# A change to a kernel

A Trainium2 kernel in raw Bass. Each change is traced through the code before it is run; then its result is given, and at the end why.

## The inputs

The reference program's inputs, by name, type and shape:

~~~text
x: float32 [32, 128, 128]
ctx_1024: float32 [32, 77, 128]
mask_1x1xSxS2_fk1: float32 [1, 1, 128, 77]
L0_attn_w_qkv: float32 [128, 3072]
L0_attn_w_gates: float32 [128, 16]
L0_attn_w_out: float32 [1024, 128]
L0_xattn_wq: float32 [128, 128]
L0_xattn_bq: float32 [128]
L0_xattn_wk: float32 [128, 128]
L0_xattn_bk: float32 [128]
L0_xattn_wv: float32 [128, 128]
L0_xattn_bv: float32 [128]
L0_xattn_wo: float32 [128, 128]
L0_xattn_bo: float32 [128]
L0_ffn_Wr: float32 [128, 8]
L0_ffn_W1: float32 [8, 128, 512]
L0_ffn_b1: float32 [8, 512]
L0_ffn_W2: float32 [8, 512, 128]
L0_ffn_b2: float32 [8, 128]
~~~

## The kernel

This version passes the check below. Parts that the changes do not touch are left out, as marked.

~~~python
from contextlib import ExitStack
import concourse.bass as bass
from concourse import mybir
ALU = mybir.AluOpType
ACT = mybir.ActivationFunctionType
AX = mybir.AxisListType
F32 = mybir.dt.float32
BF16 = mybir.dt.bfloat16
I32 = mybir.dt.int32
P = 128
B = 32
H, DH = 16, 64
INNER = H * DH
NCH = INNER // P
SOFTCAP = 50.0
S2 = 77
XD = P // H
NE, FF = 8, 512
NFC = FF // P
REGION = B * P + P
NT = 40
NBUF = 8
AHEAD = 3
ROW = P + 4
PROB, TOKEN = P, P + 1
NOBODY = 8000.0
EPS = 1e-5
HEAD_W = DH + 1
def head_of(wave, k):
    return 8 * (wave // 2) + 2 * k + wave % 2
class Chain:
    def __init__(self, eng, sem, per):
        self.eng, self.sem, self.per = eng, sem, per
    def start(self, batch):
        self.base, self.k = batch * self.per, 0
    def mark(self, ins):
        self.k += 1
        ins.then_inc(self.sem, 1)
    def need(self):
        self.eng.wait_ge(self.sem, self.base + self.k)
    def link(self, ins):
        self.mark(ins)
        self.need()
    def end(self):
        assert self.k == self.per, (self.k, self.per)
def at_least(eng, sem, value):
    if not isinstance(value, int) or value > 0:
        eng.wait_ge(sem, value)
def has(n, low, high):
    return not isinstance(n, int) or low <= n <= high
# ... lines 51 to 63 left out
def decoder_layer(nc, x, xT, ctxT, mask, w_qkv, w_gates, w_out, wq, bq, wk, bk, wv, bv, wo, bo,
                  Wr, W1, b1, W2, b2, out):
    out_rows = out.rearrange("b s d -> (b s) d")
    scratch = nc.dram_tensor("scratch", [NE * REGION + P, ROW], F32, kind="Internal").ap()
    with ExitStack() as ctx:
        def sb(name, shape, dt=F32):
            return ctx.enter_context(nc.sbuf_tensor(name, shape, dt))
        def sem(name):
            return ctx.enter_context(nc.semaphore(name))
        ps = ctx.enter_context(nc.psum_tensor("ps", [P, 8, 512], F32))
# ... lines 74 to 78 left out
        bv_sb, bo_sb = sb("bv_sb", [S2, P]), sb("bo_sb", [P, P])
        wr_sb = sb("wr_sb", [P, NE])
        w1_sb = sb("w1_sb", [P, NE * FF])
        w2_sb = sb("w2_sb", [P, NE * NFC * P])
        mask_sb = sb("mask_sb", [P, S2])
        ident = sb("ident", [P, P])
        before = sb("before", [P, P])
        ones = sb("ones", [P, P])
# ... lines 87 to 102 left out
        rgate = sb("rgate", [P, 2, 4])
        attn = sb("attn", [P, INNER])
        attnT = sb("attnT", [P, NCH, P])
        y1 = sb("y1", [P, P])
        y2 = sb("y2", [P, P])
        bn = sb("bn", [P, 2, 6])
        mv = sb("mv", [P, 2, 2])
        var_eps = sb("var_eps", [P, 2])
        rstd = sb("rstd", [P, 2])
        x1 = [sb(f"x1_{u}", [P, P]) for u in range(2)]
        x1_bo = [sb(f"x1_bo{u}", [P, P]) for u in range(2)]
        x1T = sb("x1T", [P, P])
# ... lines 115 to 123 left out
        row = [sb(f"row{u}", [P, ROW]) for u in range(2)]
        x2T = sb("x2T", [P, P])
        r_max = sb("r_max", [P, 1])
        r_low = sb("r_low", [P, NE])
# ... lines 128 to 171 left out
        proj_ready, qk_kept, v_kept = sem("proj_ready"), sem("qk_kept"), sem("v_kept")
        scores_ready, tanh_done, exp_done, causal_done = (
            sem("scores_ready"), sem("tanh_done"), sem("exp_done"), sem("causal_done"))
        av_ready, attn_kept = sem("av_ready"), sem("attn_kept")
        attnT_ready, attnT_kept = sem("attnT_ready"), sem("attnT_kept")
        y_ready, y_kept = sem("y_ready"), sem("y_kept")
        gates_ready, gates_kept, gate_exp_done = sem("gates_ready"), sem("gates_kept"), sem("gate_exp_done")
        stats_done = [sem(f"stats{k}_done") for k in (1, 2)]
        rstd_done = [sem(f"rstd{k}_done") for k in (1, 2)]
        x1_done, x1_bo_done, x2_done = sem("x1_done"), sem("x1_bo_done"), sem("x2_done")
        x1T_ready, x1T_kept = sem("x1T_ready"), sem("x1T_kept")
        qkv1_ready, qkv1_kept = sem("qkv1_ready"), sem("qkv1_kept")
        xscores_ready, xscores_kept = sem("xscores_ready"), sem("xscores_kept")
        lowest_done, shifted, xexp_done = sem("lowest_done"), sem("shifted"), sem("xexp_done")
        xrec_done, xnorm_done = sem("xrec_done"), [sem(f"xnorm_done{k}") for k in range(2)]
        xpT_ready, xpT_kept, xpT_b_kept = sem("xpT_ready"), sem("xpT_kept"), sem("xpT_b_kept")
        xav_ready, xattnT_kept = sem("xav_ready"), sem("xattnT_kept")
        y2_ready, y2_kept = sem("y2_ready"), sem("y2_kept")
        x2T_ready, x2T_kept = sem("x2T_ready"), sem("x2T_kept")
        router_ready, router_kept, r_exp_done = sem("router_ready"), sem("router_kept"), sem("r_exp_done")
        one_hot_done, place_ready, place_kept = sem("one_hot_done"), sem("place_ready"), sem("place_kept")
        row_done = sem("row_done")
# ... lines 194 to 207 left out
        N_FIRST, N_OTHER, N_FFN = 3, 10, 2
        N_POOL_CONST = 21
        N_DVE_CONST = 5
# ... lines 211 to 213 left out
        def _(sp):
            def load_batch(i, u):
                b = 2 * i + u
                if not (isinstance(b, int) and b < 2):
                    at_least(sp, gates_ready, b - 1)
                sp.dma_start(xT_sb[u][:], xT[:, bass.ds(b * P, P)]).then_inc(xT_loaded[u], 16)
                at_least(sp, qkv1_ready, b - 1)
                sp.dma_start(ctx_sb[u][:], ctxT[:, bass.ds(b * S2, S2)]).then_inc(ctx_loaded[u], 16)
                if not (isinstance(b, int) and b < 2):
                    at_least(sp, y_kept, b - 1)
                sp.dma_start(x_sb[u][:], x[bass.ds(b * P, P), :]).then_inc(x_loaded[u], 16)
# ... lines 225 to 232 left out
            for dst, src in ((wq_sb, wq), (wk_sb, wk), (wv_sb, wv), (wo_sb, wo), (bq_sb, bq), (bk_sb, bk),
                             (wr_sb, Wr), (mask_sb, mask)):
                sp.dma_start(dst[:], src).then_inc(other_w, 16)
            sp.dma_start(bv_sb[:], bv.partition_broadcast(S2)).then_inc(other_w, 16)
# ... lines 237 to 261 left out
            def load_tile(jj, k):
                j = NBUF * jj + k
                start = sp.value_load(row_at[0:1, bass.ds(j, 1)], min_val=0, max_val=NE * REGION)
                at_least(sp, stats3_done, j + 1 - NBUF)
                sp.dma_start(trow[k][:], scratch[bass.ds(start, P), :]).then_inc(trow_loaded[k], 16)
# ... lines 267 to 274 left out
        def _(pool):
            def select(out_ap, in_ap, pattern, op, base=0, cm=0, fill=0.0):
                return pool.affine_select(out=out_ap, in_=in_ap, pattern=pattern, compare_op=op,
                                          fill=fill, base=base, channel_multiplier=cm)
            count = [0]
            def const(ins):
                ins.then_inc(pool_const, 1)
                count[0] += 1
            def settle():
                pool.wait_ge(pool_const, count[0])
            for t in (ones, ident, before, head_rows):
                const(pool.memset(t[:], 1.0))
            const(pool.memset(v_exp[:], 0.0))
            const(pool.memset(half_neg[:], -0.5))
            const(pool.iota(falling[:], [[-1, NE]], base=NE, channel_multiplier=0,
                            allow_small_or_imprecise_dtypes=True))
            const(pool.iota(region_of[:], [[REGION, NE]], base=0, channel_multiplier=0,
                            allow_small_or_imprecise_dtypes=True))
            const(pool.iota(tile_no[:], [[1, NT + 1], [0, NE]], base=0, channel_multiplier=0,
                            allow_small_or_imprecise_dtypes=True))
            const(pool.memset(nobody_row[:], 0.0))
            for u in range(2):
                const(pool.memset(v1[u][:, :, DH:HEAD_W], 1.0))
                const(pool.memset(row[u][:], 0.0))
            settle()
            const(select(ident[:], ident[:], [[-1, P]], ALU.is_equal, cm=1))
            const(select(before[:], before[:], [[1, P]], ALU.is_gt, cm=-1))
            const(select(head_rows[:], head_rows[:], [[-XD, H]], ALU.is_ge, cm=1))
            const(pool.memset(nobody_row[:, :, TOKEN], NOBODY))
            for u in range(2):
                const(pool.iota(row[u][:, TOKEN:TOKEN + 1], [[0, 1]], base=(u - 2) * P, channel_multiplier=1,
                                allow_small_or_imprecise_dtypes=True))
            settle()
            const(select(head_rows[:], head_rows[:], [[XD, H]], ALU.is_ge, base=XD - 1, cm=-1))
            assert count[0] == N_POOL_CONST
            settle()
            def take_wait():
                pool.sem_inc(pool_passed, 1)
            def step(i, u):
                n = 2 * i + u
                m, r = n - 1, n - 2
                def causal(g):
                    at_least(pool, exp_done, 4 * n + g + 1)
                    take_wait()
                    select(probs[g][:], probs[g][:], [[0, 4], [1, P]], ALU.is_ge, cm=-1).then_inc(causal_done, 1)
                def inverse_std(k, count):
                    at_least(pool, stats_done[k], count)
                    take_wait()
                    pool.tensor_scalar(var_eps[:, k:k + 1], mv[:, k, 1:2], EPS, None, ALU.add).then_inc(pool_ln[k], 1)
                    at_least(pool, pool_ln[k], count)
                    take_wait()
                    pool.tensor_tensor(rstd[:, k:k + 1], var_eps[:, k:k + 1], half_neg[:], ALU.pow).then_inc(
                        rstd_done[k], 1)
                if has(n, 1, B):
                    inverse_std(0, m + 1)
                    at_least(pool, x1_done, m + 1)
                    take_wait()
                    pool.tensor_tensor(x1_bo[1 - u][:], x1[1 - u][:], bo_sb[:], ALU.add).then_inc(x1_bo_done, 1)
                if has(n, 0, B - 1):
                    causal(0)
# ... lines 335 to 340 left out
                if has(n, 1, B):
                    at_least(pool, xrec_done, 2 * m + 1)
                    take_wait()
                    pool.tensor_tensor(logits[:, 0:H // 2, :], logits[:, 0:H // 2, :],
                                       xrec[:, 0:H // 2].unsqueeze(2).broadcast_to([P, H // 2, S2]),
                                       ALU.mult).then_inc(xnorm_done[0], 1)
                if has(n, 2, B + 1):
                    if isinstance(n, int) and n == B + 1:
# ... lines 349 to 356 left out
            def tile(jj, k):
                j = 4 * jj + k
                pool.wait_ge(stats3_done, j + 1)
                take_wait()
                pool.tensor_scalar(var3[:], mv3[k % 2][:, 1:2], EPS, None, ALU.add).then_inc(pool_3, 1)
                pool.wait_ge(pool_3, j + 1)
                take_wait()
                pool.tensor_tensor(rstd3[k % 2][:], var3[:], half_neg[:], ALU.pow).then_inc(rstd3_done, 1)
                pool.wait_ge(x3_done, j + 1)
                take_wait()
                pool.indirect_dma_start(out_rows, bass.IndirectOffsetOnAxis(tok_i[k][:, 0:1], 0), x3[k][:], None,
                                        bounds_check=B * P - 1, oob_is_err=False).then_inc(out_written[k], 16)
# ... lines 369 to 372 left out
        def _(act):
            def step(i, u):
                n = 2 * i + u
                m, r = n - 1, n - 2
                def capped(g):
                    at_least(act, scores_ready, 4 * n + g + 1)
                    nc.scalar.activation(probs[g][:], ps[:, g % 2, :].rearrange("p (h i) -> p h i", h=4), ACT.Tanh,
                                         scale=1.0 / (DH ** 0.5 * SOFTCAP)).then_inc(tanh_done, 1)
                def exped(g):
                    act.wait_ge(tanh_done, 4 * n + g + 1)
                    nc.scalar.activation(probs[g][:], probs[g][:], ACT.Exp, scale=SOFTCAP).then_inc(exp_done, 1)
# ... lines 384 to 395 left out
                def keep_v(half):
                    if has(n, -1, B - 2):
                        at_least(act, proj_ready, 6 * (n + 1) + 4 + 2 * half)
                        nc.scalar.copy(v1[1 - u][:, 8 * half:8 * half + 8, 0:DH],
                                       ps[:, 7, :].rearrange("p (h d) -> p h d", d=DH)).then_inc(v_kept, 1)
                if has(n, 1, B):
                    at_least(act, lowest_done, m + 1)
                    for h in range(H // 2):
                        if h == 3:
                            keep_v(0)
                        last = nc.scalar.activation(logits[:, h, :], logits[:, h, :], ACT.Exp,
                                                    bias=lowest[:, h:h + 1], scale=-1.0,
                                                    accum_out=xsum[:, h:h + 1])
                    last.then_inc(xexp_done, 1)
                else:
                    keep_v(0)
                keep_v(1)
                if has(n, 0, B - 1):
                    for k in range(2):
                        at_least(act, attnT_ready, 2 * n + k + 1)
                        nc.scalar.copy(attnT[:, 4 * k:4 * k + 4, :],
                                       ps[:, k, :].rearrange("p (c i) -> p c i", c=4)).then_inc(attnT_kept, 1)
                if has(n, 1, B):
                    at_least(act, shifted, m + 1)
                    nc.scalar.activation(logits[:, H // 2:H, :], logits[:, H // 2:H, :], ACT.Exp,
                                         scale=-1.0).then_inc(xexp_done, 1)
                    for g in range(2):
                        at_least(act, xpT_ready, 4 * m + g + 1)
                        nc.scalar.copy(xprobsT[:, 4 * g:4 * g + 4, :],
                                       ps[0:S2, 2 + g, :].rearrange("p (h i) -> p h i", h=4)).then_inc(xpT_kept, 1)
                if has(n, 2, B + 1):
                    at_least(act, one_hot_done, r + 1)
                    nc.scalar.activation(r_exp[:], r_low[:], ACT.Exp, accum_out=r_sum[:]).then_inc(r_exp_done, 1)
            act.wait_ge(pool_const, N_POOL_CONST)
            run_steps(act, step)
            def gelu(j, k):
                act.wait_ge(hid_ready, j + 1)
                nc.scalar.activation(hid[k % 2][:], ps[:, 2 + k % 2, :], ACT.Gelu).then_inc(gelu_done, 1)
            def keep_hidT(j, k):
                act.wait_ge(hidT_ready, j + 1)
                nc.scalar.copy(hidT[k % 2][:], ps[:, 4 + k % 2, :].rearrange("p (c i) -> p c i", c=NFC)).then_inc(
                    hidT_kept, 1)
            gelu(0, 0)
            for j in range(1, AHEAD):
                gelu(j, j)
                keep_hidT(j - 1, j - 1)
            def tiles(jj):
                for k in range(NBUF):
                    j = NBUF * jj + k
                    if has(j, 0, NT - 1 - AHEAD):
                        gelu(j + AHEAD, k + AHEAD)
                    if has(j, 0, NT - AHEAD):
                        keep_hidT(j + AHEAD - 1, k + AHEAD - 1)
            with act.Fori(0, NT // NBUF - 1) as jj:
                tiles(jj)
            tiles(NT // NBUF - 1)
        @block.vector
        def _(dve):
            S, X, R = Chain(dve, dve_s, 7), Chain(dve, dve_x, 2), Chain(dve, dve_r, 10)
            T = Chain(dve, dve_t, 10 + 12)
            def step(i, u):
                n = 2 * i + u
                m, r = n - 1, n - 2
                has_s, has_x, has_r, has_p = (has(n, 0, B - 1), has(n, 1, B), has(n, 2, B + 1), has(n, -1, B - 2))
                S.start(n)
                X.start(m)
                R.start(r)
                def keep_qk(j):
                    if has_p:
                        at_least(dve, proj_ready, 6 * (n + 1) + (1, 2, 3, 5)[j])
                        bank, dst = (2, 3, 6, 6)[j], (qT, kT)[j // 2][1 - u]
                        dve.tensor_copy(dst[:, 4 * (j % 2):4 * (j % 2) + 4, :],
                                        ps[:, bank, :].rearrange("p (c t) -> p c t", c=4)).then_inc(qk_kept, 1)
                av_out = ps[:, 0:2, 0:4 * HEAD_W].rearrange("p g (k d) -> p g k d", d=HEAD_W)
                def over_sums(half):
                    at_least(dve, av_ready, 2 * n + half + 1)
                    S.mark(dve.reciprocal(rsum[:], av_out[:, :, :, DH]))
                def with_gates(half):
                    g = gate[:, 8 * half:8 * half + 8].rearrange("p (k g) -> p g k", g=2)
                    S.need()
                    S.mark(dve.tensor_tensor(rgate[:], rsum[:], g, ALU.mult))
                def normalise(half):
                    dst = attn[:, 512 * half:512 * half + 512].rearrange("p (k g d) -> p g k d", g=2, d=DH)
                    S.need()
                    dve.tensor_tensor(dst, av_out[:, :, :, 0:DH],
                                      rgate[:].unsqueeze(3).broadcast_to([P, 2, 4, DH]),
                                      ALU.mult).then_inc(attn_kept, 1)
                def masked(g):
                    at_least(dve, xscores_ready, 4 * m + g + 1)
                    dve.scalar_tensor_tensor(logits[:, 4 * g:4 * g + 4, :],
                                             ps[:, 2 + g, 0:4 * S2].rearrange("p (h k) -> p h k", h=4),
                                             -(XD ** -0.5), mask_sb[:].unsqueeze(1).broadcast_to([P, 4, S2]),
                                             ALU.mult, ALU.add).then_inc(xscores_kept, 1)
                def minimum(half):
                    heads = slice(8 * half, 8 * half + 8)
                    dve.wait_ge(xscores_kept, 4 * m + 2 * half + 2)
                    low = dve.tensor_reduce(lowest[:, heads], logits[:, heads, :], AX.X, ALU.min)
                    if half == 0:
                        low.then_inc(lowest_done, 1)
                    else:
                        X.mark(low)
                def shift():
                    heads = slice(H // 2, H)
                    X.need()
                    dve.tensor_tensor(logits[:, heads, :], logits[:, heads, :],
                                      lowest[:, heads].unsqueeze(2).broadcast_to([P, H // 2, S2]),
                                      ALU.subtract).then_inc(shifted, 1)
                def over_xsums(half):
                    heads = slice(8 * half, 8 * half + 8)
                    dve.wait_ge(xexp_done, 2 * m + half + 1)
                    if half == 1:
                        X.mark(dve.tensor_reduce(xsum[:, heads], logits[:, heads, :], AX.X, ALU.add))
                        X.need()
                    dve.reciprocal(xrec[:, heads], xsum[:, heads]).then_inc(xrec_done, 1)
                    if half == 1:
                        dve.wait_ge(xrec_done, 2 * m + 2)
                        dve.tensor_tensor(logits[:, heads, :], logits[:, heads, :],
                                          xrec[:, heads].unsqueeze(2).broadcast_to([P, H // 2, S2]),
                                          ALU.mult).then_inc(xnorm_done[1], 1)
                if has_x:
                    dve.wait_ge(rstd_done[0], m + 1)
                    dve.tensor_scalar(x1[1 - u][:], y1[:], mv[:, 0, 0:1], rstd[:, 0:1], ALU.subtract,
                                      ALU.mult).then_inc(x1_done, 1)
                if has_r:
                    for g in (2, 3):
                        at_least(dve, xpT_ready, 4 * r + g + 1)
                        dve.tensor_copy(xprobsT[:, 4 * g:4 * g + 4, :],
                                        ps[0:S2, 2 + g, :].rearrange("p (h i) -> p h i", h=4)).then_inc(xpT_b_kept, 1)
                keep_qk(0)
                keep_qk(1)
                if has_r:
                    at_least(dve, xav_ready, r + 1)
                    dve.tensor_copy(xattnT[:], ps[:, 6, 0:P]).then_inc(xattnT_kept, 1)
                    at_least(dve, y2_ready, r + 1)
                    dve.wait_ge(x1_bo_done, r + 1)
                    dve.tensor_tensor(y2[:], ps[:, 7, 0:P], x1_bo[u][:], ALU.add).then_inc(y2_kept, 1)
                if has_x:
                    at_least(dve, x1T_ready, m + 1)
                    dve.tensor_copy(x1T[:], ps[:, 4, 0:P]).then_inc(x1T_kept, 1)
                if has_r:
                    dve.wait_ge(y2_kept, r + 1)
                    R.link(dve.bn_stats(bn[:, 1, :], y2[:]))
                    dve.sem_inc(dve_passed, 1)
                    dve.bn_aggr(mv[:, 1, :], bn[:, 1, :]).then_inc(stats_done[1], 1)
                keep_qk(2)
                if has_s:
                    at_least(dve, gate_exp_done, n + 1)
                    S.mark(dve.tensor_scalar(gate_1[:], gate_e[:], 1.0, None, ALU.add))
                if has_x:
                    at_least(dve, qkv1_ready, m + 1)
                    dve.tensor_scalar(q1T[:], ps[:, 7, 0:P], bq_sb[:, 0:1], None, ALU.add)
                if has_s:
                    S.need()
                    S.mark(dve.reciprocal(gate[:], gate_1[:]))
                if has_x:
                    dve.scalar_tensor_tensor(k_exp[:], ps[:, 7, P:P + S2].unsqueeze(1).broadcast_to([P, 4, S2]),
                                             bk_sb[:, 0:1], in_group[:].unsqueeze(2).broadcast_to([P, 4, S2]),
                                             ALU.add, ALU.mult)
                    dve.tensor_tensor(v_diag, ps[0:S2, 7, 2 * P:3 * P].rearrange("p (c h d) -> p c h d", c=4, h=4),
                                      bv_sb[:, :].rearrange("p (c h d) -> p c h d", c=4, h=4),
                                      ALU.add).then_inc(qkv1_kept, 1)
                if has_r:
                    at_least(dve, rstd_done[1], r + 1)
                    at_least(dve, scattered[u], 16 * (i - 1))
                    dve.tensor_scalar(row[u][:, 0:P], y2[:], mv[:, 1, 0:1], rstd[:, 1:2], ALU.subtract,
                                      ALU.mult).then_inc(x2_done, 1)
                if has_s:
                    over_sums(0)
                    with_gates(0)
                    normalise(0)
                if has_x:
                    masked(0)
                    masked(1)
                    minimum(0)
                    masked(2)
                    masked(3)
                if has_s:
                    over_sums(1)
                    with_gates(1)
                    normalise(1)
                if has_x:
                    over_xsums(0)
                if has_r:
                    at_least(dve, x2T_ready, r + 1)
                    dve.tensor_copy(x2T[:], ps[:, 4, 0:P]).then_inc(x2T_kept, 1)
                if has_x:
                    minimum(1)
                if has_r:
                    at_least(dve, router_ready, r + 1)
                    lg = ps[:, 5, 0:NE]
                    R.mark(dve.tensor_reduce(r_max[:], lg, AX.X, ALU.max))
                if has_x:
                    shift()
                if has_r:
                    R.need()
                    R.mark(dve.tensor_scalar(r_low[:], lg, r_max[:, 0:1], None, ALU.subtract))
                    R.mark(dve.scalar_tensor_tensor(r_key[:], lg, r_max[:, 0:1], falling[:], ALU.is_equal, ALU.mult))
                keep_qk(3)
                if has_r:
                    R.need()
                    R.mark(dve.tensor_reduce(r_first[:], r_key[:], AX.X, ALU.max))
                if has_p:
                    at_least(dve, gates_ready, n + 2)
                    dve.tensor_copy(gate_z[:], ps[:, 3, 0:H]).then_inc(gates_kept, 1)
                if has_r:
                    R.need()
                    dve.tensor_scalar(one_hot_b[:], falling[:], r_first[:, 0:1], None, ALU.is_equal)
                    dve.tensor_scalar(one_hot[:], falling[:], r_first[:, 0:1], None,
                                      ALU.is_equal).then_inc(one_hot_done, 1)
                if has_x:
                    over_xsums(1)
                    X.end()
                if has_r:
                    at_least(dve, place_ready, r + 1)
                    R.mark(dve.tensor_tensor(r_at[:], ps[:, 5, P:P + NE], placed[:], ALU.add))
                    R.need()
                    dve.tensor_tensor(placed[:], ps[:, 5, P + NE:P + 2 * NE], placed[:], ALU.add).then_inc(place_kept, 1)
                    dve.wait_ge(one_hot_done, r + 1)
                    R.mark(dve.tensor_tensor(r_pos[:], r_at[:], one_hot[:], ALU.mult))
                    R.mark(dve.tensor_scalar(row[u][:, TOKEN:TOKEN + 1], row[u][:, TOKEN:TOKEN + 1], 2.0 * P, None,
                                             ALU.add))
                    R.need()
                    R.mark(dve.tensor_reduce(pos_f[:], r_pos[:], AX.X, ALU.add))
                    R.need()
                    R.mark(dve.tensor_copy(pos_i[u][:], pos_f[:]))
                    dve.wait_ge(r_exp_done, r + 1)
                    R.need()
                    dve.reciprocal(row[u][:, PROB:PROB + 1], r_sum[:]).then_inc(row_done, 1)
                if isinstance(n, int) and n == B:
                    dve.wait_ge(place_kept, r + 1)
                    dve.tensor_copy(tail_i[:], placed[:]).then_inc(tail_done, 1)
                if has_s:
                    at_least(dve, y_ready, n + 1)
                    dve.wait_ge(x_loaded[u], 16 * (i + 1))
                    dve.tensor_tensor(y1[:], ps[:, 6, 0:P], x_sb[u][:], ALU.add).then_inc(y_kept, 1)
                    dve.wait_ge(y_kept, n + 1)
                    S.link(dve.bn_stats(bn[:, 0, :], y1[:]))
                    dve.sem_inc(dve_passed, 1)
                    dve.bn_aggr(mv[:, 0, :], bn[:, 0, :]).then_inc(stats_done[0], 1)
                    S.end()
                if has_r:
                    R.end()
            def split_biases():
                dve.wait_ge(b_loaded, 32)
                for w in range(2):
                    T.link(dve.tensor_copy(b_part[w][0][:], b_in[w][:]))
                    T.link(dve.tensor_tensor(b_rest[w][:], b_in[w][:], b_part[w][0][:], ALU.subtract))
                    T.link(dve.tensor_copy(b_part[w][1][:], b_rest[w][:]))
                    T.link(dve.tensor_tensor(b_rest[w][:], b_rest[w][:], b_part[w][1][:], ALU.subtract))
                    T.link(dve.tensor_copy(b_part[w][2][:], b_rest[w][:]))
                dve.memset(ones_3[:], 1.0).then_inc(b_split, 1)
            v_diag = bass.AP(v_exp[:].tensor, v_exp[:].offset, [list(v_exp[:].ap[0]), [P, 4], [32 + XD, 4], [1, XD]])
            dve.wait_ge(pool_const, N_POOL_CONST)
            dve.tensor_reduce(in_group[:], head_rows[:, :].rearrange("p (g k) -> p k g", g=4), AX.X,
                              ALU.add).then_inc(dve_const, 1)
            dve.wait_ge(other_w, 16 * N_OTHER)
            dve.tensor_scalar(mask_sb[:], mask_sb[:], 1.0e9, None, ALU.mult).then_inc(dve_const, 1)
            dve.tensor_copy(before_b[:], before[:]).then_inc(dve_const, 1)
            dve.tensor_copy(ones_b[:], ones[:]).then_inc(dve_const, 1)
            dve.tensor_copy(placed[:], region_of[:]).then_inc(dve_const, 1)
            dve.wait_ge(dve_const, N_DVE_CONST)
            T.start(0)
            run_steps(dve, step, split_biases)
            dve.wait_ge(place_kept, B)
            T.link(dve.tensor_tensor(n_rows[:], placed[:], region_of[:], ALU.subtract))
            T.link(dve.tensor_scalar(n_tiles_i[:], n_rows[:], P - 1.0, None, ALU.add))
            T.link(dve.tensor_scalar(n_tiles_i[:], n_tiles_i[:], P.bit_length() - 1, None, ALU.logical_shift_right))
            T.link(dve.tensor_copy(n_tiles[:], n_tiles_i[:]))
            T.link(dve.tensor_tensor_scan(tile_end[:], ones[:, 0:NE], n_tiles[:], 0.0, ALU.mult, ALU.add))
            def over_tiles(t):
                return t[0:1, :].unsqueeze(1).broadcast_to([1, NT + 1, NE])
            T.link(dve.tensor_tensor(past[:], tile_no[:], over_tiles(tile_end), ALU.is_ge))
            T.link(dve.tensor_reduce(t_exp[:], past[:], AX.X, ALU.add))
            T.link(dve.tensor_tensor(past[:], past[:], over_tiles(n_tiles), ALU.mult))
            T.link(dve.tensor_reduce(t_start[:], past[:], AX.X, ALU.add))
            T.link(dve.tensor_tensor(t_row[:], tile_no[:, :, 0], t_start[:], ALU.subtract))
            T.link(dve.tensor_scalar(t_start[:], t_exp[:], float(REGION), None, ALU.mult))
            T.link(dve.scalar_tensor_tensor(t_row[:], t_row[:], float(P), t_start[:], ALU.mult, ALU.add))
            dve.tensor_scalar(row_at[:], t_row[:], float(NE * REGION), None, ALU.min).then_inc(table_done, 1)
            dve.tensor_scalar(exp_at[:], t_exp[:], NE - 1.0, None, ALU.min).then_inc(table_done, 1)
            T.end()
            def keep_xeT(j, k):
                dve.wait_ge(xeT_ready, j + 1)
                dve.tensor_copy(xeT[k % 2][:], ps[:, k % 2, 0:P]).then_inc(xeT_kept, 1)
            def residual(j, k, use):
                dve.wait_ge(y3_ready, j + 1)
                at_least(dve, x3_done, j - 1)
                dve.scalar_tensor_tensor(y3[k % 2][:], ps[:, 6 + k % 2, 0:P], trow[k][:, PROB:PROB + 1],
                                         trow[k][:, 0:P], ALU.mult, ALU.add).then_inc(y3_kept, 1)
                at_least(dve, out_written[k % 4], 16 * use)
                dve.tensor_copy(tok_i[k % 4][:], trow[k][:, TOKEN:TOKEN + 1])
                dve.wait_ge(y3_kept, j + 1)
                dve.bn_stats(bn3[:], y3[k % 2][:]).then_inc(dve_3, 1)
                dve.wait_ge(dve_3, j + 1)
                dve.sem_inc(dve_passed, 1)
                dve.bn_aggr(mv3[k % 2][:], bn3[:]).then_inc(stats3_done, 1)
            def norm3(j, k):
                dve.wait_ge(rstd3_done, j + 1)
                dve.tensor_scalar(x3[k % 4][:], y3[k % 2][:], mv3[k % 2][:, 0:1], rstd3[k % 2][:, 0:1],
                                  ALU.subtract, ALU.mult).then_inc(x3_done, 1)
            def tiles(jj):
                for k in range(NBUF):
                    j = NBUF * jj + k
                    if has(j, 0, NT - 1 - AHEAD):
                        keep_xeT(j + AHEAD, k + AHEAD)
                    residual(j, k, 2 * jj + k // 4)
                    if has(j, 1, NT):
                        norm3(j - 1, k - 1)
# ... lines 704 to 711 left out
        def _(pe):
            mm, tr = pe.matmul, pe.transpose
            def step(i, u):
                n = 2 * i + u
                m, r = n - 1, n - 2
                has_s, has_x, has_r, has_p = (has(n, 0, B - 1), has(n, 1, B), has(n, 2, B + 1), has(n, -1, B - 2))
                def scores(g):
                    if g == 0:
# ... lines 720 to 723 left out
                    for k in range(4):
                        for w in range(2):
                            h = head_of(g + w, k)
                            rows = slice(DH * (h % 2), DH * (h % 2) + DH)
                            last = mm(ps[:, w, k * P:(k + 1) * P], kT[u][rows, h // 2, :], qT[u][rows, h // 2, :],
                                      start=True, stop=True)
                            if k == 3:
                                last.then_inc(scores_ready, 1)
                def project(j, chunk=None):
                    if not has_p:
                        return
                    bank = (2, 3, 6, 7, 6, 7)[j]
                    xt = xT_sb[1 - u]
                    if j == 0:
                        pe.wait_ge(xT_loaded[1 - u], 16 * (i + u + 1))
                        at_least(pe, xpT_kept, 2 * (n - 2) + 1)
                    elif j == 1:
                        at_least(pe, gates_kept, n + 1)
                        at_least(pe, xpT_kept, 2 * (n - 2) + 2)
                    elif j == 2:
                        at_least(pe, y_kept, n)
                        at_least(pe, xattnT_kept, n - 1)
                    elif j == 4:
                        at_least(pe, qk_kept, 4 * (n + 1) + 3)
                    elif j == 5:
                        at_least(pe, v_kept, 2 * (n + 1) + 1)
                    for c in range(4) if chunk is None else (chunk,):
                        if j % 2 == 0 or j == 1:
                            part, half = (0, 0, 1, None, 1)[j], (0, 1, 0, None, 1)[j]
                            e = part * INNER + (4 * half + c) * P
                            last = mm(ps[:, bank, c * P:(c + 1) * P], wqkv_sb[:, e:e + P], xt[:], start=True, stop=True)
                        elif chunk is not None:
                            e = 2 * INNER + c * P
                            last = mm(ps[:, bank, c * P:(c + 1) * P], xt[:], wqkv_sb[:, e:e + P], start=True, stop=True)
                    if j == 5:
                        last = mm(ps[:, bank, :], xt[:], wqkv_sb[:, 2 * INNER + 512:3 * INNER], start=True, stop=True)
                    if chunk is None or chunk == 3:
                        last.then_inc(proj_ready, 1)
                def weigh(half):
                    if half == 0:
                        at_least(pe, tanh_done, 4 * n + 4)
                        at_least(pe, v_kept, 2 * (n + 1))
                    else:
                        at_least(pe, attn_kept, 2 * n + 1)
                    for w in range(2):
                        g = 2 * half + w
                        at_least(pe, causal_done, 4 * n + g + 1)
                        for k in range(4):
                            last = mm(ps[:, w, k * HEAD_W:(k + 1) * HEAD_W], probs[g][:, k, :],
                                      v1[u][:, head_of(g, k), :], start=True, stop=True)
                    last.then_inc(av_ready, 1)
                def project_out(half):
                    at_least(pe, attnT_kept, 2 * n + half + 1)
                    if has_p:
                        at_least(pe, qk_kept, 4 * (n + 2))
                    for c in range(4 * half, 4 * half + 4):
                        last = mm(ps[:, 6, 0:P], attnT[:, c, :], wout_sb[:, c, :], start=(c == 0),
                                  stop=(c == NCH - 1))
                    if half:
                        last.then_inc(y_ready, 1)
                def transpose_probs(half, b):
                    at_least(pe, xnorm_done[half], b + 1)
                    for g in (2 * half, 2 * half + 1):
                        at_least(pe, xscores_kept, 4 * b + g + 1)
                        for k in range(4):
                            last = tr(ps[0:S2, 2 + g, k * P:(k + 1) * P], logits[:, 4 * g + k, :], ident[:])
                        last.then_inc(xpT_ready, 1)
                if has_s:
                    if isinstance(n, int) and n < 2:
                        pe.wait_ge(v_kept, 2 * (n + 1))
                    scores(0)
                if has_r:
                    at_least(pe, x2T_kept, r)
                    at_least(pe, place_kept, r)
                    transpose_probs(1, r)
                project(0)
                project(1)
                if has_r:
                    at_least(pe, xpT_kept, 2 * (r + 1))
                    at_least(pe, xpT_b_kept, 2 * (r + 1))
                    at_least(pe, y_kept, min(n, B))
                    for k in range(4):
                        for c in range(4):
                            last = mm(ps[32 * c:32 * c + 32, 6, 0:P], v_exp[:, 4 * c + k, :],
                                      xprobsT[:, 4 * c + k, :], start=(k == 0), stop=(k == 3))
                    last.then_inc(xav_ready, 1)
                if has_s:
                    scores(2)
                if has_r:
                    at_least(pe, v_kept, 2 * min(n + 1, B))
                    at_least(pe, xattnT_kept, r + 1)
                    mm(ps[:, 7, 0:P], xattnT[:], wo_sb[:], start=True, stop=True).then_inc(y2_ready, 1)
                if has_x:
                    at_least(pe, xpT_b_kept, 2 * (n - 2) + 1)
                    at_least(pe, x1_done, m + 1)
                    tr(ps[:, 4, 0:P], x1[1 - u][:], ident[:]).then_inc(x1T_ready, 1)
                project(2)
                if has_x:
                    at_least(pe, y2_kept, n - 1)
                    at_least(pe, x1T_kept, m + 1)
                    at_least(pe, ctx_loaded[1 - u], 16 * (i + u))
                    mm(ps[:, 7, 0:P], wq_sb[:], x1T[:], start=True, stop=True)
                    mm(ps[:, 7, P:P + S2], wk_sb[:], ctx_sb[1 - u][:], start=True, stop=True)
                    mm(ps[0:S2, 7, 2 * P:3 * P], ctx_sb[1 - u][:], wv_sb[:], start=True,
                       stop=True).then_inc(qkv1_ready, 1)
                if has_s:
                    weigh(0)
                if has_x:
                    at_least(pe, qkv1_kept, m + 1)
                for g in range(4):
                    if has_x:
                        if has_p and g < 2:
                            at_least(pe, qk_kept, 4 * (n + 1) + g + 1)
                        elif g == 0:
                            at_least(pe, xpT_kept, 2 * (n - 2) + 1)
                        elif g == 1:
                            at_least(pe, xpT_kept, 2 * (n - 2) + 2)
                            at_least(pe, gates_kept, B)
                        rows = slice(32 * g, 32 * g + 32)
                        mm(ps[:, 2 + g, 0:4 * S2], q1T[rows, :], k_exp[rows, :, :].rearrange("p h k -> p (h k)"),
                           start=True, stop=True).then_inc(xscores_ready, 1)
                    project(3, g)
                if has_s:
                    weigh(1)
                if has_r:
                    at_least(pe, x2_done, r + 1)
                    at_least(pe, xpT_b_kept, 2 * (r + 1))
                    if has_x:
                        at_least(pe, xscores_kept, 4 * m + 3)
                    tr(ps[:, 4, 0:P], row[u][:, 0:P], ident[:]).then_inc(x2T_ready, 1)
                project(4)
                if has_r:
                    at_least(pe, x2T_kept, r + 1)
                    if has_x:
                        at_least(pe, xscores_kept, 4 * m + 4)
                    mm(ps[:, 5, 0:NE], x2T[:], wr_sb[:], start=True, stop=True).then_inc(router_ready, 1)
                project(5)
                if has_p:
                    if has_x:
                        at_least(pe, xscores_kept, 4 * m + 2)
                    else:
                        at_least(pe, qk_kept, 4 * (n + 1) + 2)
                    mm(ps[:, 3, 0:H], xT_sb[1 - u][:], wg_sb[:], start=True, stop=True).then_inc(gates_ready, 1)
                if has_s:
                    at_least(pe, attn_kept, 2 * n + 2)
                    for w in range(2):
                        for c in range(4):
                            last = tr(ps[:, w, c * P:(c + 1) * P], attn[:, (4 * w + c) * P:(4 * w + c + 1) * P],
                                      ident[:])
                        last.then_inc(attnT_ready, 1)
                    project_out(0)
                if has_x:
                    if has_p:
                        at_least(pe, gates_kept, n + 2)
                    transpose_probs(0, m)
                if has_r:
                    at_least(pe, one_hot_done, r + 1)
                    mm(ps[:, 5, P:P + NE], before_b[:], one_hot_b[:], start=True, stop=True)
                    mm(ps[:, 5, P + NE:P + 2 * NE], ones_b[:], one_hot_b[:], start=True,
                       stop=True).then_inc(place_ready, 1)
                if has_s:
                    project_out(1)
            pe.wait_ge(first_w, 16 * N_FIRST)
            pe.wait_ge(pool_const, N_POOL_CONST)
            pe.wait_ge(dve_const, N_DVE_CONST)
            pe.wait_ge(other_w, 16 * N_OTHER)
            run_steps(pe, step)
            def T(j, k, jj):
                pe.wait_ge(trow_loaded[k % NBUF], 16 * (jj + k // NBUF + 1))
                at_least(pe, xeT_kept, j - 1)
                tr(ps[:, k % 2, 0:P], trow[k % NBUF][:, 0:P], ident[:]).then_inc(xeT_ready, 1)
            def hidden(j, k, e):
                pe.wait_ge(xeT_kept, j + 1)
                at_least(pe, gelu_done, j - 1)
                mm(ps[:, 2 + k % 2, :], ones_3[:], b1_3[:, bass.ds(e * FF, FF)], start=True, stop=False)
                mm(ps[:, 2 + k % 2, :], xeT[k % 2][:], w1_sb[:, bass.ds(e * FF, FF)], start=False,
                   stop=True).then_inc(hid_ready, 1)
            def hidden_T(j, k):
                pe.wait_ge(gelu_done, j + 1)
                at_least(pe, hidT_kept, j - 1)
                for c in range(NFC):
                    last = tr(ps[:, 4 + k % 2, c * P:(c + 1) * P], hid[k % 2][:, c * P:(c + 1) * P], ident[:])
                last.then_inc(hidT_ready, 1)
            def output(j, k, e):
                pe.wait_ge(hidT_kept, j + 1)
                at_least(pe, y3_kept, j - 1)
                mm(ps[:, 6 + k % 2, 0:P], ones_3[:], b2_3[:, bass.ds(e * P, P)], start=True, stop=False)
                for c in range(NFC):
                    last = mm(ps[:, 6 + k % 2, 0:P], hidT[k % 2][:, c, :], w2_sb[:, bass.ds(e * FF + c * P, P)],
                              start=False, stop=(c == NFC - 1))
                last.then_inc(y3_ready, 1)
            def expert(j):
                return pe.value_load(exp_at[0:1, bass.ds(j, 1)], min_val=0, max_val=NE - 1)
            pe.wait_ge(ffn_w, 16 * N_FFN)
            pe.wait_ge(b_placed, 16 * 6)
            pe.wait_ge(table_done, 2)
            T(0, 0, 0)
            T(1, 1, 0)
            hidden(0, 0, expert(0))
            T(2, 2, 0)
            hidden(1, 1, expert(1))
            hidden_T(0, 0)
            hidden(2, 2, expert(2))
            hidden_T(1, 1)
            def tiles(jj):
                chosen = {0: expert(NBUF * jj)}
                for k in range(NBUF):
                    j = NBUF * jj + k
                    more = has(j, 0, NT - 1 - AHEAD)
                    if more:
                        T(j + AHEAD, k + AHEAD, jj)
                    output(j, k, chosen[k])
                    if more:
                        chosen[k + AHEAD] = expert(j + AHEAD)
                        hidden(j + AHEAD, k + AHEAD, chosen[k + AHEAD])
                    if k + 1 < AHEAD:
                        chosen[k + 1] = expert(j + 1)
                    if has(j, 0, NT - AHEAD):
                        hidden_T(j + AHEAD - 1, k + AHEAD - 1)
            tiles(0)
            with pe.Fori(1, NT // NBUF - 1) as jj:
                tiles(jj)
            tiles(NT // NBUF - 1)
_OUT = (B, P, P)
def kernel(x, ctx_1024, mask_1x1xSxS2_fk1, L0_attn_w_qkv, L0_attn_w_gates, L0_attn_w_out,
           L0_xattn_wq, L0_xattn_bq, L0_xattn_wk, L0_xattn_bk, L0_xattn_wv, L0_xattn_bv, L0_xattn_wo, L0_xattn_bo,
           L0_ffn_Wr, L0_ffn_W1, L0_ffn_b1, L0_ffn_W2, L0_ffn_b2):
    import numpy as np
    import concourse.bacc as bacc
    from concourse.bass_utils import run_bass_kernel_spmd
    x = np.asarray(x)
    ctx = np.asarray(ctx_1024)
    arrays = {
        "x": x.reshape(B * P, P),
        "xT": x.transpose(2, 0, 1).reshape(P, B * P),
        "ctxT": ctx.transpose(2, 0, 1).reshape(P, B * S2),
        "mask": np.asarray(mask_1x1xSxS2_fk1).reshape(P, S2),
        "w_qkv": L0_attn_w_qkv, "w_gates": L0_attn_w_gates, "w_out": L0_attn_w_out,
        "wq": L0_xattn_wq, "bq": np.asarray(L0_xattn_bq).reshape(P, 1),
        "wk": L0_xattn_wk, "bk": np.asarray(L0_xattn_bk).reshape(P, 1),
        "wv": L0_xattn_wv, "bv": L0_xattn_bv, "wo": L0_xattn_wo, "bo": L0_xattn_bo,
        "Wr": L0_ffn_Wr, "W1": L0_ffn_W1, "b1": L0_ffn_b1, "W2": L0_ffn_W2, "b2": L0_ffn_b2,
    }
    nc = bacc.Bacc("TRN2", target_bir_lowering=False, num_devices=1)
    args, ins = [], {}
    for name, a in arrays.items():
        a = np.ascontiguousarray(a)
        ins[f"in_{name}"] = a
        args.append(nc.dram_tensor(f"in_{name}", a.shape, mybir.dt.from_np(a.dtype), kind="ExternalInput").ap())
    out = nc.dram_tensor("out", _OUT, F32, kind="ExternalOutput").ap()
# ... lines 974 to 977 left out
~~~

## The check

Each version is built for the chip and then run in the instruction-level simulator with its race detector on. The run must end, and the outputs must be finite and agree with the reference within bounds. A version can fail by a data race, a semaphore race, a deadlock, NaN or inf, wrong values, a read of memory that it has not written, or a refusal by the build. The simulator fills memory that was never written with NaN and refuses most reads of bytes that still belong to an earlier tile. The race detector takes semaphore waits and drains, with what follows from them, as order. Queue order serves between TensorE's matmuls and transposes, except in the row-tile case below; on another engine it does not order a compute instruction's write after an earlier compute instruction's read, whatever the distance. It also counts as data races, when nothing orders them, two engines on one PSUM bank and 32-partition quadrant, reads included; two matmuls from different row tiles of one tiling mode into one bank and quadrant; and two Pool instructions in which different Q7 cores both read or both write the same 16 partitions, the cores being counted from each operand's start partition. A wait on an engine's compute instruction covers its earlier compute instructions. Most reads of SBUF or PSUM bytes last written under another tensor's name are refused, padding included.

## Change 1, to the kernel above

~~~diff
--- before.py
+++ after.py
@@ -512,15 +512,15 @@
                         dve.tensor_tensor(logits[:, heads, :], logits[:, heads, :],
                                           xrec[:, heads].unsqueeze(2).broadcast_to([P, H // 2, S2]),
                                           ALU.mult).then_inc(xnorm_done[1], 1)
-                if has_x:
-                    dve.wait_ge(rstd_done[0], m + 1)
-                    dve.tensor_scalar(x1[1 - u][:], y1[:], mv[:, 0, 0:1], rstd[:, 0:1], ALU.subtract,
-                                      ALU.mult).then_inc(x1_done, 1)
                 if has_r:
                     for g in (2, 3):
                         at_least(dve, xpT_ready, 4 * r + g + 1)
                         dve.tensor_copy(xprobsT[:, 4 * g:4 * g + 4, :],
                                         ps[0:S2, 2 + g, :].rearrange("p (h i) -> p h i", h=4)).then_inc(xpT_b_kept, 1)
+                if has_x:
+                    dve.wait_ge(rstd_done[0], m + 1)
+                    dve.tensor_scalar(x1[1 - u][:], y1[:], mv[:, 0, 0:1], rstd[:, 0:1], ALU.subtract,
+                                      ALU.mult).then_inc(x1_done, 1)
                 keep_qk(0)
                 keep_qk(1)
                 if has_r:
@@ -569,17 +569,16 @@
                     minimum(0)
                     masked(2)
                     masked(3)
+                    minimum(1)
                 if has_s:
                     over_sums(1)
                     with_gates(1)
                     normalise(1)
-                if has_x:
-                    over_xsums(0)
                 if has_r:
                     at_least(dve, x2T_ready, r + 1)
                     dve.tensor_copy(x2T[:], ps[:, 4, 0:P]).then_inc(x2T_kept, 1)
                 if has_x:
-                    minimum(1)
+                    over_xsums(0)
                 if has_r:
                     at_least(dve, router_ready, r + 1)
                     lg = ps[:, 5, 0:NE]
@@ -852,12 +851,6 @@
                         at_least(pe, xscores_kept, 4 * m + 3)
                     tr(ps[:, 4, 0:P], row[u][:, 0:P], ident[:]).then_inc(x2T_ready, 1)
                 project(4)
-                if has_r:
-                    at_least(pe, x2T_kept, r + 1)
-                    if has_x:
-                        at_least(pe, xscores_kept, 4 * m + 4)
-                    mm(ps[:, 5, 0:NE], x2T[:], wr_sb[:], start=True, stop=True).then_inc(router_ready, 1)
-                project(5)
                 if has_p:
                     if has_x:
                         at_least(pe, xscores_kept, 4 * m + 2)
@@ -871,6 +864,13 @@
                             last = tr(ps[:, w, c * P:(c + 1) * P], attn[:, (4 * w + c) * P:(4 * w + c + 1) * P],
                                       ident[:])
                         last.then_inc(attnT_ready, 1)
+                if has_r:
+                    at_least(pe, x2T_kept, r + 1)
+                    if has_x:
+                        at_least(pe, xscores_kept, 4 * m + 4)
+                    mm(ps[:, 5, 0:NE], x2T[:], wr_sb[:], start=True, stop=True).then_inc(router_ready, 1)
+                project(5)
+                if has_s:
                     project_out(0)
                 if has_x:
                     if has_p:
~~~

### Trace

1. The hunks, in order.
 - DVE: the x1 write (y1, mv, rstd, x1_done) moves behind the two xprobsT copies (banks 4 and 5, xpT_b_kept).
 - DVE: `minimum(1)` (logits and lowest, heads 8..15, X mark) moves ahead of `over_sums(1)`. `over_xsums(0)` (xsum, xrec, xrec_done) moves behind the x2T copy.
 - PE: the router matmul (bank 5, router_ready) and `project(5)` (bank 7, xT_sb[1-u], proj_ready) leave their place ahead of the gates matmul (bank 3, gates_ready).
 - PE: both are re-inserted behind the attn transposes (banks 0 and 1) and ahead of `project_out(0)`.

2. Can the later x1 block a cycle? The copies wait `xpT_ready, 4 * r + g + 1` from `transpose_probs(1, r)`, which PE issues before its first x1_done wait. That call needs xnorm_done[1] of the previous step. The printed waits contain no dependency back on x1.

3. Chain X: `minimum(1)` marks k=1, `shift` needs k=1, and `over_xsums(1)` marks k=2, equal to per=2. The order of marks holds. `minimum(1)` waits `xscores_kept, 4 * m + 4`, which covers earlier DVE work, including the last read of lowest. ACT concurrently touches heads 0..7 only. xrec_done still rises as 2m+1, then 2m+2.

4. Does the later `over_xsums(0)` close a cycle? PE reaches the x2T transpose after `weigh(1)`, without needing xrec_done. Its first need for it is `transpose_probs(0, m)` through Pool, placed later. ACT's xexp_done needs `keep_v(0)`, hence proj_ready 6(n+1)+4 from `project(3)`, which is earlier on PE. No cycle.

5. PE progress at n=5: the transposes need attn_kept 12 from `normalise(1)`, which DVE issues before x2T and router_ready. ACT executes `keep_v(1)` before its attnT copies, so `project(5)` must precede `project_out(0)`; it does. `project(5)` waits v_kept 13 from `keep_v(0)`. At n=31 has_p is false and `project(5)` returns at once. At n=33 only the r part runs.

6. PSUM: the gates matmul lost the preceding wait xscores_kept 4m+4, but bank 3 was read by `masked(1)`, covered by its own 4m+2. With has_x false, qk_kept 4(n+1)+2 covers `keep_qk(1)`. Bank 5 keeps both router waits. Bank 7 keeps the v_kept wait. Banks 0 and 1 keep attn_kept 2n+2.

7. Which signal frees xT_sb? SP has `at_least(sp, gates_ready, b - 1)` followed by the DMA into xT_sb[u]. The gates matmul of batch b-2 raises gates_ready to b-1. In the old order it was the last reader of that buffer; now `project(5)` of batch b-2 reads `xt = xT_sb[1 - u]` after it. Does anything else order the DMA after that read?

8. Middle trip, b=10: `load_batch` for b=9 earlier waited `y_kept, b - 1` = 8 before its x_sb load. y_kept 8 comes from step n=7, after y_ready 8 from `project_out(1)`, behind that step's `project(5)` of batch 8. The SP wait closes this case. For b=3, the load of b=2 waited y_kept 1, behind step 0's `project(5)`; also closed.

9. First reuse, b=2 into xT_sb[0]: a `load_batch` for b=1 would be exempt through `isinstance(b, int) and b < 2`, and its qkv1_ready argument would be 0. So only gates_ready 1 remains. At n=-1, u=1, PE issues projects 0 to 4, then the gates matmul on xT_sb[0] with `.then_inc(gates_ready, 1)`, skips the s and r parts, then waits v_kept 1 and issues `project(5)`, reading xT_sb[0]. The SP DMA for b=2 can start as soon as gates_ready is 1. Neither v_kept nor proj_ready is waited on by SP in the printed lines.

10. Could an earlier completion cover it? The gates increment covers only earlier PE work, and `project(5)` is later. DMA and TensorE are independent apart from semaphores, as the Trainium skill's architecture page says of unsynchronised access. The read and write hit the same 128x128 bytes. SP's lines around the calls are partly left out; what is printed shows no closing wait.

11. Weighing: every other moved access closes by a named wait, and no cycle appeared. The batch 2 xT load against `project(5)` of batch 0 lacks order on any schedule by happens-before, so the detector should report a data race. The residual doubt is an unseen SP wait between the loads of batches 1 and 2.

Verdict before the run: it fails with a data race (chance of passing: 12 in 100).

### Result

The version failed with a data race.

~~~text
RaceCondition: Single-core race (core 0)
WRITE(xT_sb0) without proper synchronization with prior op READ(xT_sb0) which is PE instruction #22, but this WRITE is only synchronized with PE instructions through #21. The current op is SDMA packets on HWDGE queue of SP (qSPDynamicHW) engines 0,1,2,3,4,5,6,7,8,9,10,11,12,13,14,15 (#23 on engine 0).
Prior Instruction I-2941 :  PE Matmult wait:S[v_kept]>=1 out=[dt.float32@ps_set+3584:[[4096, 128], [1, 512]]] in=[dt.float32@wqkv_sb_set+2560:[[3072, 128], [1, 512]], dt.float32@xT_sb0_set:[[128, 128], [1, 128]]] start_tensor_calc=True stop_tensor_calc=True tile_size=(128, 128) tile_position=(0, 0)  update:S[proj_ready]++1
Current Instruction I-89 :  SP DMACopy out=[dt.float32@xT_sb0_set:[[128, 128], [1, 128]], R64[SP_bcreg0_lo:SP_bcreg0_hi]] in=[dt.float32@in_xT_set:R[SP_tmp_87][[4096, 128], [1, 128]], R64[SP_bcreg0_lo:SP_bcreg0_hi]] queue=qSPDynamicHW mode=Copy oob_is_err=True cce_op=AluOpType.bypass single_packet=False ant_dge_precooked=True  update:S[xT_loaded0]+=16
~~~

## Trying a fix

Step 9 found it: PE instruction #22 in the message is `project(5)` of batch 0 (wait v_kept>=1), and gates_ready 1 covers PE only through #21. I-89 writes xT_sb0 for batch 2. SP must await the last reader, whose proj_ready count is 6 * (b - 1).

~~~diff
--- before.py
+++ after.py
@@ -216,5 +216,5 @@
                 b = 2 * i + u
                 if not (isinstance(b, int) and b < 2):
-                    at_least(sp, gates_ready, b - 1)
+                    at_least(sp, proj_ready, 6 * (b - 1))
                 sp.dma_start(xT_sb[u][:], xT[:, bass.ds(b * P, P)]).then_inc(xT_loaded[u], 16)
                 at_least(sp, qkv1_ready, b - 1)
~~~

Each batch raises proj_ready six times, `project(5)` last, so batch b-2 ends at 6 * (b - 1): 6 for b=2. The gates matmul is earlier on PE and remains covered. That `project(5)` runs in step b-3 and needs no load of batch b, so no printed cycle arises. A left-out SP line relying on gates_ready, or a second fault among the other moved lines, is the remaining risk; their printed waits appear to hold. Chance of passing: 88 in 100.

The patched version passed the check.

The run confirms that the wait on `proj_ready` removes the reported race and that no other fault shows in the check; the patched version was not run on a chip. It cures the fault. The gates matmul stays covered, being earlier on PE. All moves of the change stay. The wait for `project(5)` is the order that was missing. That matmul now stands behind the attn transposes and the router matmul on PE, so the wait on its count covers these too where the step has them, although they do not read `xT_sb`. No hunk was tested alone.

## Why change 1 failed

The deciding rule is the check's: a wait on an engine's compute instruction covers that instruction and the engine's earlier compute instructions. In the kernel before the change, `project(5)` stood ahead of the gates matmul, so the wait on the gates increment covered both readers.

On a chip the DMA could overwrite `xT_sb[0]` before or during the read and give batch 0 wrong V values. The Trainium skill's architecture page calls unsynchronised access to the same memory a real hazard.

The trace in hindsight. The forecast before the first run was right. Step 9 decided it, and step 7 had raised the question. Step 8 correctly found later reuse closed through `y_kept`: 8 for b=10 and 1 for b=3. Step 10 is wrong on the size: the read and the write share 128x128 float32 elements of 4 bytes each, not 128x128 bytes. The overlap itself is as it says. Steps 8 to 11 leaned on SP's call sequence, which is partly left out. The result settles step 11's doubt about "an unseen SP wait between the loads of batches 1 and 2": none orders this pair. The no-cycle findings in steps 2, 4 and 5 were not run beyond the point of the error in the failing version, but the patched version keeps its DVE and PE order and ran to the end.

To carry over. When a matmul moves past the instruction whose increment frees its input buffer, check that the refill is still ordered after every reader, by that increment or by another wait. Test the first reuse by hand, because waits skipped for the first loads may be what covers the later trips.
